# A change to a kernel

A Trainium2 kernel in raw Bass. Each change is traced through the code before it is run; then its result is given, and at the end why.

## The kernel

This version passes the check below. Parts that the changes do not touch are left out, as marked.

~~~python
from contextlib import ExitStack
import numpy as np
import concourse.bass as bass
from concourse import mybir
F32 = mybir.dt.float32
F32R = mybir.dt.float32r
U32 = mybir.dt.uint32
ALU = mybir.AluOpType
ACT = mybir.ActivationFunctionType
AX = mybir.AxisListType
P = 128
IMAGES, SEQ, D = 16, 37, 256
# ... lines 13 to 16 left out
PADDED = TILES * P
LAST = TOKENS - (TILES - 1) * P
HALF = TOKENS // 2
Q_COLS = PADDED + 64
KT = D // P
PK = PATCH_DIM // P
HEADS, HD = 16, 16
HPT = P // HD
# ... lines 25 to 52 left out
WEIGHT_FROM, WEIGHT_COLS = offsets([p for parts in WEIGHTS.values() for p in parts])
WEIGHT_AT, FIRST_COLS = offsets(WEIGHTS["tok"] + WEIGHTS["l0"])
# ... lines 55 to 76 left out
def constants():
# ... lines 78 to 93 left out
    sparse = np.zeros((SEQ, SEQ), f)
    for r in range(SEQ):
        sparse[r, r] = 1
# ... lines 97 to 173 left out
def build(nc, a, out):
    with ExitStack() as ctx:
# ... lines 176 to 190 left out
        ps = ctx.enter_context(nc.psum_tensor("ps", [P, 8, 512], F32))
# ... lines 192 to 196 left out
        xn = sb("xn", [P, TILES, D])
# ... lines 198 to 200 left out
        def weight(name, k=KT):
            at, width = WEIGHT_AT[name]
            return w_sb[:, at:at + width].rearrange("p (k n) -> p k n", k=k)
# ... lines 204 to 206 left out
        def row(name, n=None):
            at, width = ROW_AT[name]
            return row_sb[:, at:at + (n or width)]
        def const(name):
            at, width = CONST_AT[name]
            return const_sb[:, at:at + width]
# ... lines 213 to 218 left out
        def stay_awake(pe, count, bank=1):
            for _ in range(count):
                pe.matmul(ps[:, bank, 0:P], ident, ident, start=True, stop=True)
# ... lines 222 to 259 left out
        def latents_of(w):
            def follow(pe, t):
                if t == 0:
                    pe.wait_ge(loaded["mla"], 16)
                for k in range(KT):
                    pe.matmul(ps[:, 4 + t // 4, (t % 4) * P:(t % 4 + 1) * P], w[:, k, :], x_fm[:, k, t * P:(t + 1) * P],
                              start=(k == 0), stop=(k == KT - 1))
            return follow
        def norm_parts(src, dst, rms=False, scale=None, follow=None):
# ... lines 269 to 299 left out
            def tensor(pe):
# ... lines 301 to 310 left out
                stay_awake(pe, 5)
# ... lines 312 to 321 left out
            def scalar(act):
                for t in range(TILES):
                    act.wait_ge(norm["turned"], TILES * n + t + 1)
                    c = slice(t * P, (t + 1) * P)
                    if scale is None:
# ... lines 327 to 329 left out
                    for k in range(KT):
                        mv = act.activation(x_fm[:, k, c], ps[:, t % 4, k * P:(k + 1) * P], ACT.Copy, scale=col(scale, k))
                    mv.then_inc(norm["copied"], 1)
            return vector, gpsimd, tensor, scalar
        def load(sp, layer):
            parts = WEIGHTS[layer]
            to, at = WEIGHT_AT[parts[0][0]][0], WEIGHT_FROM[parts[0][0]][0]
            width = sum(WEIGHT_FROM[parts[-1][0]]) - at
            sp.dma_start(w_sb[:, to:to + width], a["weights"][:, at:at + width]).then_inc(loaded[layer], 16)
# ... lines 339 to 342 left out
        def fetch(sp, name, width, e, u):
            sp.dma_start(expert_w[0][:, u, 0:width], a[name][bass.ds(e, 1), :, :].rearrange("e p n -> p (e n)"))\
                .then_inc(s_w[u], 16)
        def tokens():
            with ExitStack() as st:
# ... lines 348 to 359 left out
                vector, gpsimd, tensor, scalar = norm_parts(h, xn, follow=values_of("l0", value_terms("l0_v")))
                ON_ACT = 4
                tok_w = weight("tok_w", PK)
# ... lines 363 to 373 left out
                with nc.Block() as block:
                    @block.sync
                    def _(sp):
                        sp.dma_start(w_sb[:, w_at:w_at + half_w], a["weights"][:, w_from:w_from + half_w])\
                            .then_inc(loaded["tok"], 16)
                        for t in range(TILES):
                            patches(sp, t, t % 2 == 0)
                        sp.wait_ge(s_pat[3], 16)
                        sp.wait_ge(s_fm[3], 16)
                        load(sp, "l0")
                        sp.dma_start(row_sb[:, FIRST_ROW:], a["rows"][:, FIRST_ROW:]
                                     .broadcast_to([P, ROW_COLS - FIRST_ROW])).then_inc(loaded["rows"], 16)
                        sp.wait_ge(loaded["l0"], 16)
                        load(sp, "l1")
                    @block.scalar
                    def _(act):
# ... lines 390 to 407 left out
                        for k in range(ON_ACT):
                            act.activation(tok_ws[:, k, :], tok_w[:, k, :], ACT.Copy, scale=col("ln1_g", k))\
# ... lines 410 to 418 left out
                    def _(pool):
# ... lines 420 to 435 left out
                        pool.tensor_tensor(row("cls"), row("cls"), row("cls_pos"), ALU.add).then_inc(s_cls, 1)
# ... lines 437 to 440 left out
                        for g, (t0, t1) in enumerate(GROUPS):
# ... lines 442 to 445 left out
                            group_power(pool, stat_bufs["affine"], GROUPS[g], False, s_rstd2)
                            pool.wait_ge(s_rstd2, 2 * g + 1)
                            r = stat_bufs["affine"][3][:, t0:t1]
# ... lines 449 to 451 left out
                    def _(pe):
# ... lines 453 to 469 left out
                        stay_awake(pe, 6, 2)
# ... lines 471 to 491 left out
                        stay_awake(pe, 14)
                        tensor(pe)
                    @block.vector
                    def _(dve):
                        link, signal, wait, count = ordered(dve, s_chain)
                        _, mv, ve, _ = stat_bufs["norm"]
                        stats2, mv2, ve2, r2 = stat_bufs["affine"]
                        def fix(t):
                            if t == 0:
                                dve.wait_ge(s_cls, 1)
                            link(dve.tensor_scalar(fixed[:, t, :], row("ln2_b"), const("is_patch")[:, t:t + 1], None,
                                                   ALU.mult))
                            dve.scalar_tensor_tensor(out=fixed[:, t, :], in0=row("cls"), scalar=const("is_cls")[:, t:t + 1],
                                                     in1=fixed[:, t, :], op0=ALU.mult, op1=ALU.add).then_inc(s_fix, 1)
                        def first(g):
# ... lines 507 to 516 left out
                            for t in range(t0, t1):
                                signal(dve.scalar_tensor_tensor(out=h[:, t, :], in0=z[t], scalar=mv2[:, t, 0:1],
                                                                in1=row("ln2_g"), op0=ALU.subtract, op1=ALU.mult))
# ... lines 520 to 543 left out
        def affine_first(dve, link, signal, wait, x, s_mm, s_var, gain, value, g):
            bufs = stat_bufs["affine"]
# ... lines 546 to 579 left out
        def attend(tag, placed, later, ctx_fm, q_fm, k_fm, eq_fm=None, ek_fm=None, mask=None, mask_op=None, scale=1.0, then=None):
            second = eq_fm is not None
            NMM = 2 if second else 1
            SETS = 1 if second else 2
# ... lines 584 to 589 left out
            v_bd, _, s_placed, _, place = placed
            with ExitStack() as st:
                k_bd = sb(f"{tag}_k_bd", [P, IMAGES, NMM, KT, QUAD, SEQ], where=st)
                if second:
# ... lines 594 to 599 left out
                e_sc = sb(f"{tag}_e_sc", [P, HEADS, SEQ], where=st) if second else None
# ... lines 601 to 603 left out
                p_left = sb(f"{tag}_p_left", [P, BLOCKS, IMAGES * STRIDE], where=st)
                recip = sb(f"{tag}_recip", [P, 2, HEADS], where=st)
                ctx_tm = sb(f"{tag}_ctx_tm", [P, 2, HEADS, HD], where=st)
                s_kbd, s_kbd_v, s_scores, s_read, s_soft, s_shift, s_probs, s_pt, s_pfm, s_av, s_ctx, s_ct, s_ctfm, s_norm, \
                    s_pad, s_end, s_clear_p, s_none, s_left, s_kbd_a = (sem(f"{tag}_{n}", st) for n in (
                        "kbd", "kbd_v", "scores", "read", "soft", "shift", "probs", "pt", "pfm", "av", "ctx", "ct", "ctfm",
# ... lines 610 to 617 stand in the diff
                by_pool = [builds(n)[ON_DVE[n]:] for n in range(BUNCH)]
                def bunch(n):
                    return n if n < REST else n - 1
                def made(parts, n):
                    return sum(len(p) for p in parts[0:n + 1])
                def bank(n, m):
                    return 2 * m if second else 2 * (n % 2)
                def keys(eng, b, m):
                    src = (k_fm, ek_fm)[m][:, :, b * SEQ:(b + 1) * SEQ]
                    return eng.tensor_tensor(k_bd[:, b, m, :, :, :],
                                             spread(src, "p k (o j) -> p k o j", [P, KT, QUAD, SEQ], o=1), hm, ALU.mult)
                def act_keys(act, n, m):
                    src = (k_fm, ek_fm)[m][:, :, 4 * n * SEQ:4 * (n + 1) * SEQ].rearrange("p k (b j) -> p b k j", j=SEQ)
                    for o in range(QUAD):
                        act.activation(k_bd[:, 4 * n:4 * n + 4, m, :, o, :], src, ACT.Copy,
                                       scale=const("headmask4")[:, o:o + 1]).then_inc(s_kbd_a, 1)
# ... lines 634 to 640 left out
                with nc.Block() as block:
                    @block.sync
                    def _(sp):
                        place(sp, later)
                        if then is not None:
                            then(sp)
                    @block.gpsimd
                    def _(pool):
                        for n in range(BUNCH):
                            for b, m in by_pool[n]:
                                keys(pool, b, m).then_inc(s_kbd, 1)
                            if n == 0:
                                pool.memset(probs[:, :, HEADS * SEQ:], 0.0).then_inc(s_pad, 1)
                        pool.memset(p_left[:, :, :], 0.0).then_inc(s_clear_p, 1)
                        pool.memset(ctx_fm[:, :, TOKENS:], 0.0).then_inc(s_end, 1)
# ... lines 656 to 668 stand in the diff
                                act.wait_ge(s_pt, e + 1)
                                if e >= 2 and e != REST:
                                    act.wait_ge(s_av, e - 1)
                                if e == REST:
                                    act.wait_ge(s_clear_p, 1)
                                for b0, b1 in ((0, 4), (4, BLOCKS)):
# ... lines 675 to 683 left out
                            if 0 <= n - 3:
# ... lines 685 to 687 left out
                                if e != REST:
                                    dst = ctx_fm[:, :, 4 * bunch(e) * SEQ:4 * (bunch(e) + 1) * SEQ]
# ... lines 690 to 692 left out
                                else:
                                    dst = ctx_fm[:, :, 0:TOKENS].rearrange("p k (b j) -> p k b j", j=SEQ)[:, :, :, WIDE:SEQ]
                                    act.activation(dst, src.rearrange("p (k b r) -> p k b r", k=KT, b=IMAGES)[:, :, :, 0:LEFT],
                                                   ACT.Copy).then_inc(s_ctfm, 1)
                            if n < STEPS:
# ... lines 698 to 700 left out
                                act.activation(probs[:, n % 2, 0:HEADS * SEQ],
                                               shifted[:, n % 2, :, :].rearrange("p h j -> p (h j)"),
                                               ACT.Exp, scale=scale).then_inc(s_probs, 1)
                    @block.tensor
                    def _(pe):
# ... lines 706 to 717 left out
                        def contexts(e):
                            pe.wait_ge(s_ctx, e + 1)
                            if e >= 1:
                                pe.wait_ge(s_ctfm, e)
                            for k in range(KT):
                                mm = pe.transpose(ps[:, 7, k * P:(k + 1) * P],
# ... lines 724 to 732 stand in the diff
                                    if (bunch(n), NMM - 1) in by_act:
                                        pe.wait_ge(s_kbd_a, QUAD * (by_act.index((bunch(n), NMM - 1)) + 1))
                                else:
                                    pe.wait_ge(s_kbd, made(by_pool, BUNCH - 1))
                                    pe.wait_ge(s_kbd_a, QUAD * len(by_act))
                                    pe.wait_ge(s_left, NMM)
# ... lines 739 to 754 left out
                                mm.then_inc(s_scores, 1)
                            if n == STEPS:
                                pe.wait_ge(s_read, STEPS)
                                pe.wait_ge(s_pfm, 2 * REST + 2)
                                rest_values(range(0, BLOCKS // 2))
                            if 0 <= n - 1 < STEPS:
# ... lines 761 to 769 stand in the diff
                                mm.then_inc(s_pt, 1)
                            if n == STEPS:
                                rest_values(range(BLOCKS // 2, BLOCKS)).then_inc(s_av, 1)
                            if 0 <= n - 3 < REST:
                                contexts(n - 3)
                            if 0 <= n - 2 < STEPS and n - 2 != REST:
                                e = n - 2
# ... lines 777 to 791 left out
                        stay_awake(pe, 3)
                        contexts(STEPS - 1)
                        stay_awake(pe, 4)
                    @block.vector
                    def _(dve):
# ... lines 797 to 806 left out
                        for n in range(STEPS + 2):
                            if n < STEPS:
                                u = n % 2
                                own_mask = mask[:, SEQ:] if n == REST else mask[:, 0:SEQ]
# ... lines 811 to 813 left out
                                if n >= 2:
                                    dve.wait_ge(s_probs, n - 1)
                                if second:
# ... lines 817 to 819 left out
                                else:
                                    dve.tensor_tensor(raw, scores(n, 0), mask4, mask_op).then_inc(s_read, 1)
# ... lines 822 to 839 left out
        def project(tag, layer, jobs, v_terms, v_bias=None, v_tm=None, pads=(), between=None, prepare=None, then=None, layers=(), made=True):
# ... lines 841 to 849 left out
            with ExitStack() as st:
# ... lines 851 to 859 left out
                with nc.Block() as block:
                    @block.tensor
                    def _(pe):
# ... lines 863 to 884 left out
                        if rot:
                            pe.wait_ge(s_vout, TILES)
                            stay_awake(pe, 4 if swap is False else 14, 7)
                    @block.vector
                    def _(dve):
# ... lines 890 to 912 left out
                        for i, ((_, _, dst, bias, _, _), half) in enumerate(units):
# ... lines 914 to 930 left out
                            elif slot % 2:
                                dve.wait_ge(s_unit, i + 1)
                                dst, src = dst[:, c0:c0 + HALF], ps[:, slot, 0:HALF]
                                if bias is None:
                                    dve.tensor_copy(dst, src).then_inc(s_free[slot], 1)
                                else:
                                    dve.tensor_scalar(dst, src, bias, None, ALU.add).then_inc(s_free[slot], 1)
                            other_stage("dve", dve, i)
                    @block.scalar
                    def _(act):
                        if not rot:
                            for i, ((_, _, dst, bias, _, _), half) in enumerate(units):
                                slot, c0 = i % slots, half * HALF
                                if slot % 2 == 0:
                                    act.wait_ge(s_unit, i + 1)
                                    act.activation(dst[:, c0:c0 + HALF], ps[:, slot, 0:HALF], ACT.Identity,
                                                   bias=0.0 if bias is None else bias).then_inc(s_free[slot], 1)
                                other_stage("act", act, i)
                        if swap:
                            for i in range(len(units)):
                                slot = i % slots
                                act.wait_ge(s_t, i + 1)
                                if i >= 2:
                                    act.wait_ge(s_free[(i - 2) % slots], (i - 2) // slots + 1)
                                for low, high in ((0, 64), (64, 0)):
                                    act.activation(swapped[low:low + 64, i % 2, :], ps[high:high + 64, slot, 0:HALF],
                                                   ACT.Copy).then_inc(s_swap, 1)
                    @block.gpsimd
                    def _(pool):
                        for p in pads:
                            pool.memset(p, 0.0).then_inc(s_pads, 1)
                        if prepare is not None:
                            prepare(pool)
                        if rot:
                            for i, ((_, _, dst, _, _, _), half) in enumerate(units[:-1]):
                                c0 = half * HALF
                                pool.wait_ge(s_t, i + 1)
                                pool.wait_ge(s_free[i % slots], i // slots + 1)
                                pool.tensor_tensor(dst[:, c0:c0 + HALF], t1[:, i % RING, :], t2[:, i % RING, :],
                                                   ALU.add).then_inc(s_sum, 1)
                        for i in range(len(units)):
                            other_stage("pool", pool, i)
                    @block.sync
                    def _(sp):
                        if own_v:
                            for t in range(TILES):
                                sp.wait_ge(s_vout, t + 1)
                                sp.dma_start(v_dram[t * P:(t + 1) * P, :], v_tm[:, t, :]).then_inc(s_vd, 16)
                            sp.wait_ge(s_vd, 16 * TILES)
                        other_stage("sp", sp, 0)
                        if then is not None:
                            then(sp)
                        for name in layers:
                            load(sp, name)
        def plain(w_name, dst, bias=None):
            w = weight(w_name)
            return [([(w[:, k, m * P:(m + 1) * P], x_fm[:, k, :]) for k in range(KT)], None, dst[:, m, :],
# ... lines 988 to 1000 stand in the diff
                            for k in range(KT):
                                mm = pe.matmul(ps[:, 4 + t // 2, (t % 2) * D:(t % 2 + 1) * D],
                                               ctx_fm[:, k, t * P:(t + 1) * P],
                                               weight(w_name)[:, k, :], start=(k == 0), stop=(k == KT - 1))
                            if t % 2 or t == TILES - 1:
                                mm.then_inc(s_mm, 1)
                        if two:
                            stay_awake(pe, 26)
                        tensor(pe)
                    @block.scalar
                    def _(act):
                        scalar(act)
                    @block.gpsimd
                    def _(pool):
                        if bias is not None:
                            for t in range(TILES):
                                pool.tensor_tensor(target[:, t, :], target[:, t, :], bias, ALU.add)\
                                    .then_inc(s_bias, 1)
                        if affine is not None:
                            for t in range(TILES):
                                pool.tensor_tensor(h[:, t, :], h[:, t, :], affine[1], ALU.add).then_inc(s_off, 1)
                        if two:
                            for g, tiles in enumerate(GROUPS):
                                pool.wait_ge(s_var, g + 1)
                                group_power(pool, stat_bufs["affine"], tiles, False, s_rstd)
                        gpsimd(pool)
                    @block.vector
                    def _(dve):
                        link, signal, wait, count = ordered(dve, s_add)
                        def value(t):
                            if bias is not None:
                                dve.wait_ge(s_bias, t + 1)
                            return dve.tensor_tensor(target[:, t, :], ps[:, 4 + t // 2, (t % 2) * D:(t % 2 + 1) * D],
                                                     target[:, t, :], ALU.add)
                        def ready(dve, g):
# ... lines 1036 to 1039 left out
                            else:
# ... lines 1041 to 1044 left out
                                _, mv, _, r = stat_bufs["affine"]
                                if affine is not None:
                                    dve.wait_ge(s_off, TILES)
                                for t in range(*GROUPS[g]):
                                    if affine is not None:
                                        signal(dve.scalar_tensor_tensor(
                                            out=h[:, t, :], in0=target[:, t, :], scalar=r[:, t:t + 1],
                                            in1=h[:, t, :], op0=ALU.mult, op1=ALU.add))
                                    else:
                                        signal(dve.tensor_scalar(to[:, t, :], target[:, t, :], mv[:, t, 0:1],
                                                                 r[:, t:t + 1], ALU.subtract, ALU.mult))
                            wait()
                        def first(g):
                            affine_first(dve, link, signal, wait, target, s_mm, s_var,
                                         None if affine is None else affine[0], value, g)
# ... lines 1060 to 1062 left out
        def mix_values(st, v_fm, v_tm):
# ... lines 1064 to 1075 left out
            def tensor(pe, i):
                if i == 3:
                    for t in range(TILES):
                        for k in range(KT):
                            mm = pe.matmul(ps[:, 4, t * 32:(t + 1) * 32], x_fm[:, k, t * P:(t + 1) * P],
                                           weight("l0_ampph")[:, k, :], start=(k == 0), stop=(k == KT - 1))
                    mm.then_inc(s_ap, 1)
                t = i - FIRST
                if 0 <= t < TILES:
                    if t >= 3:
                        pe.wait_ge(s_sup, t - 2)
                    for k in range(KT):
                        mm = pe.matmul(ps[:, 5 + t % 3, k * D:(k + 1) * D], v_fm[:, k, t * P:(t + 1) * P],
                                       weight("l0_mix")[:, k, :], start=True, stop=True)
                    mm.then_inc(s_mm, 1)
            def scalar(act, i):
                if i == 4:
# ... lines 1093 to 1096 left out
                    act.activation(sn[:, :, :], ph[:, :, :], ACT.Sin, scale=PI).then_inc(s_act, 1)
                    act.activation(hs[:, :, :], ph[:, :, :], ACT.Sin, scale=PI / 2).then_inc(s_act, 1)
            def vector(dve, i):
                if i == 3:
# ... lines 1101 to 1103 left out
                    link(dve.tensor_tensor(
                        ap_[:, :, :], ps[:, 4, 0:TILES * 32].rearrange("p (t n) -> p t n", t=TILES),
                        spread(row("l0_ampphb"), "p (a n) -> p a n", [P, TILES, 32], a=1), ALU.add))
# ... lines 1107 to 1117 left out
                if 0 <= t < TILES:
# ... lines 1119 to 1123 left out
                    link(dve.tensor_tensor(bank, bank, row("l0_mixb"), ALU.add))
# ... lines 1125 to 1145 left out
        def attend_wide(replica, ctx_fm, q_fm, k_fm, scale):
            pairs = IMAGES // 2
            units = pairs * KT
            with ExitStack() as st:
# ... lines 1150 to 1155 left out
                s_scores, s_chain, s_probs, s_pt, s_pfm, s_av, s_ctx, s_ct, s_ctfm, s_total = (
                    sem(f"l1_{n}", st) for n in ("scores", "chain", "probs", "pt", "pfm", "av", "ctx",
                                                 "ct", "ctfm", "total"))
                with nc.Block() as block:
                    @block.tensor
                    def _(pe):
                        for q in range(2):
                            for p in range(4 * q, 4 * q + 4):
                                for hd in range(KT):
                                    for s in range(2):
                                        c = (2 * p + s) * SEQ
                                        mm = pe.matmul(
                                            ps[64 * s:64 * s + 64, q, ((p % 4) * 2 + hd) * SEQ:((p % 4) * 2 + hd + 1) * SEQ],
                                            q_fm[:, hd, c:c + 64], k_fm[:, hd, c:c + SEQ], start=True, stop=True)
                            mm.then_inc(s_scores, 1)
                        for b in range(4):
                            if b in (0, 2):
                                stay_awake(pe, 3, 7)
                            pe.wait_ge(s_probs, b // 2 + 1)
# ... lines 1175 to 1199 left out
                        stay_awake(pe, 5, 6)
                    @block.vector
                    def _(dve):
                        link, signal, wait, count = ordered(dve, s_chain)
                        for q in range(2):
                            dve.wait_ge(s_scores, q + 1)
                            sc = ps[:, q, 0:8 * SEQ].rearrange("p (n j) -> p n j", j=SEQ)
                            link(dve.tensor_tensor(sc, sc, spread(const("causal")[:, 2 * SEQ:], "p (a j) -> p a j",
                                                                        [P, 8, SEQ], a=1), ALU.add))
                            link(dve.tensor_reduce(top[:, q, :], sc, AX.X, ALU.max))
                            signal(dve.tensor_tensor(shifted[:, q, :, :], sc,
                                                           spread(top[:, q, :], "p (n o) -> p n o", [P, 8, SEQ], o=1),
                                                           ALU.subtract))
                        for q in range(2):
                            dve.wait_ge(s_probs, q + 1)
                            signal(dve.tensor_reduce(total[:, 8 * q:8 * q + 8], shifted[:, q, :, :], AX.X, ALU.add))
                        wait()
                        link(dve.reciprocal(total[:, :], total[:, :]))
                        for b in range(4):
                            dve.wait_ge(s_av, b + 1)
                            dve.tensor_tensor(
                                ctx_tm[0:PAIR, 2 * b:2 * b + 2, :].rearrange("p a (h d) -> p (a h) d", h=KT),
                                ps[0:PAIR, (6 + b) % 8, :].rearrange("p (n d) -> p n d", n=4),
                                spread(total[0:PAIR, 4 * b:4 * b + 4], "p (n o) -> p n o", [PAIR, 4, P], o=1),
                                ALU.mult).then_inc(s_ctx, 1)
                    @block.scalar
                    def _(act):
                        for q in range(2):
                            act.wait_ge(s_chain, 3 * (q + 1))
                            act.activation(shifted[:, q, :, :], shifted[:, q, :, :], ACT.Exp, scale=scale)\
                                .then_inc(s_probs, 1)
                        for b in range(4):
                            act.wait_ge(s_pt, b + 1)
                            act.activation(p_fm[0:SEQ, 4 * b:4 * b + 4, :],
                                           ps[0:SEQ, 2 + b, :].rearrange("p (n r) -> p n r", n=4)[:, :, 0:PAIR],
                                           ACT.Copy).then_inc(s_pfm, 1)
                        for b in range(4):
                            act.wait_ge(s_ct, b + 1)
                            for p in range(2):
                                src = ps[:, 2 + b, p * 2 * P:(p + 1) * 2 * P].rearrange("p (k s j) -> p k s j", k=KT, s=2)
                                c = (2 * b + p) * 2 * SEQ
                                act.activation(ctx_fm[:, :, c:c + 2 * SEQ].rearrange("p k (s j) -> p k s j", s=2),
                                               src[:, :, :, 0:SEQ], ACT.Copy).then_inc(s_ctfm, 1)
        def placed_across(where):
# ... lines 1244 to 1247 left out
            ON_DVE, PIECE = 24, 2
            s_placed = [sem(f"l3a_placed{i}", where) for i in range(len(parts))]
            def clear(pool):
                pool.memset(v_bd[:, 0:8, :, :, 0:HD], 0.0).then_inc(s_clear, 1)
                pool.memset(v_bd[:, 8:ON_DVE, :, :, 0:HD], 0.0).then_inc(s_clear, 1)
# ... lines 1253 to 1255 left out
            def clear_piece(dve, i):
                b0 = ON_DVE + i * PIECE
                dve.memset(v_bd[:, b0:b0 + PIECE, :, :, 0:HD], 0.0).then_inc(s_clear_v, 1)
            def place(sp, which):
                src = v_dram[0:TOKENS, :].rearrange("(s b) (k h d) -> s b k h d", b=SEQ, k=KT, h=HPT)
                for part in which:
                    b0, b1 = parts[part]
                    sp.wait_ge(s_clear, min(part + 1, 2))
                    if part == 2:
                        sp.wait_ge(s_clear_v, (4 * groups - ON_DVE) // PIECE)
# ... lines 1266 to 1270 left out
        def attend_across(placed, ctx_fm, q_fm, k_fm, scale):
# ... lines 1272 to 1274 left out
            v_bd, s_clear, s_placed, _, place, _, s_clear_v = placed
            with ExitStack() as st:
# ... lines 1277 to 1284 left out
                s_stage, s_kbd, s_kbd_v, s_scores, s_shift, s_probs, s_pt, s_pfm, s_av, s_ctx, \
# ... lines 1286 to 1292 left out
                def block_diagonal(eng, n, u, c):
                    src = k_fm[:, :, bass.ds(n * 4 + c, TOKENS)]
                    src = src.rearrange("p k (s b) -> p k b s", b=SEQ)[:, :, 0:1, :]
                    return eng.tensor_tensor(k_bd[:, u, c, :, :, :], src.broadcast_to([P, KT, HPT, S]), hm, ALU.mult)
                with nc.Block() as block:
                    @block.sync
                    def _(sp):
                        place(sp, (1, 2))
                        fetch_l3(sp)
                    @block.gpsimd
                    def _(pool):
                        def step(n, u, r, has):
                            if not has(n):
                                return
                            if has(n - 2):
                                pool.wait_ge(s_scores, n - 1)
                            for c in range(AT_FIRST if isinstance(n, int) and n == 0 else ON_POOL):
                                block_diagonal(pool, n, u, c).then_inc(s_kbd, 1)
                        pipeline(pool, groups, 0, step)
                    @block.scalar
                    def _(act):
                        act.preload_act_table(ACT.Exp)
                        act.sem_inc(s_ctfm, 1)
                        def stage(n, u):
                            act.activation(q_st[:, u, :, :, 0:S], positions(q_fm, n), ACT.Copy).then_inc(s_stage, 1)
                        def step(n, u, r, has):
# ... lines 1319 to 1335 left out
                            if has(n):
                                act.wait_ge(s_shift, n + 1)
                                act.activation(probs[:, u, :], shifted[:, u, :, :].rearrange("p h j -> p (h j)"),
                                               ACT.Exp, scale=scale).then_inc(s_probs, 1)
                        pipeline(act, groups, 2, step)
                    @block.tensor
                    def _(pe):
                        def step(n, u, r, has):
                            v = 1 - u
                            if has(n - 1):
                                pe.wait_ge(s_probs, n)
# ... lines 1347 to 1429 left out
                    def _(act):
                        act.activation(lat[:, 0:512], ps[:, 4, 0:512], ACT.Copy).then_inc(s_cp, 1)
                    @block.vector
                    def _(dve):
                        dve.tensor_copy(lat[:, 512:TOKENS], ps[:, 5, 0:TOKENS - 512]).then_inc(s_cp, 1)
                    @block.gpsimd
                    def _(pool):
                        pool.memset(lat[:, TOKENS:], 0.0).then_inc(s_cp, 1)
# ... lines 1438 to 1450 left out
        def tiled_experts(tag, w_in, E, top, widths, router, bias=None, clipped=False, down_b=None,
# ... lines 1452 to 1466 left out
            with ExitStack() as st:
# ... lines 1468 to 1545 left out
                with nc.Block() as block:
# ... lines 1547 to 1731 left out
                    def _(act):
# ... lines 1733 to 1746 left out
                        def copy_x(n):
# ... lines 1748 to 1754 left out
                            for k in range(KT):
                                act.activation(xg_fm[:, n % 2, k, :], ps[:, 2 + n % 2, k * P:(k + 1) * P], ACT.Copy,
                                               scale=col(x_scale, k)).then_inc(s_xfm, 1)
                        if dense is None:
                            copy_x(0)
                        for n in range(S + NT + 1):
# ... lines 1761 to 1763 left out
                            if n < NT and clipped:
# ... lines 1765 to 1770 left out
                                for m in range(MT):
                                    c = bias_at + MT + m
                                    act.activation(up_sb[:, n % 2, m * P:(m + 1) * P], ps[:, 1, m * P:(m + 1) * P],
                                                   ACT.Identity, bias=ring[:, n % RING, c:c + 1]).then_inc(s_upb, 1)
# ... lines 1775 to 2018 left out
        def column_experts(tag, held, w_in, E, top, H, R, gu_by, dn_by, after, ahead=(), bias=None, dense=None, source=None,
# ... lines 2020 to 2036 left out
            with ExitStack() as st:
# ... lines 2038 to 2123 left out
                with nc.Block() as block:
                    @block.sync
                    def _(sp):
                        sp.dma_start(x_dram.rearrange("(t p) d -> p t d", p=P), source[:, :, :]).then_inc(s_xd, 16)
                        for name in ahead:
                            load(sp, name)
                        sp.wait_ge(s_expert, 1)
                        for n in range(NS if mine["sp"][0] else 0):
                            if n >= 2:
                                sp.wait_ge(s_up, S + n - 1)
                            for c in mine["sp"][0]:
                                e = held_by(sp, n, c)
                                sp.dma_start(own_gu[:, c - 1, n % 2, :],
                                             a[w_in][bass.ds(e + first, 1), :, 0:GU].rearrange("e p n -> p (e n)"))\
                                    .then_inc(s_gu[c][n % 2], 16)
                        bring_back(sp, range(0, TILES, 2))
# ... lines 2140 to 2175 left out
                    def _(pe):
# ... lines 2177 to 2213 left out
                        for n in range(N + 2):
                            r = n - S
                            if n < N:
# ... lines 2217 to 2221 left out
                                for which, (_, wide, s_made, s_free) in enumerate(parts):
                                    if n >= 2:
                                        pe.wait_ge(s_free, n - 1)
                                    to = made_at(n, which)
# ... lines 2226 to 2289 left out
                    def _(act):
# ... lines 2291 to 2303 left out
                        def copy_x(n):
# ... lines 2305 to 2311 left out
                            for k in range(KT if S else 0):
                                act.activation(xg_fm[:, n % 2, k, :], src[:, k * P:(k + 1) * P], ACT.Copy,
                                               scale=col(x_scale, k)).then_inc(s_xfm, 1)
# ... lines 2315 to 2504 left out
        def chunked_experts():
# ... lines 2506 to 2516 left out
            with ExitStack() as st:
# ... lines 2518 to 2544 left out
                s_mm, s_chain, s_tables, s_zero, s_chosen, s_cnt, s_in, s_marks, s_hits, s_sums, s_rows, s_to, s_xd, s_e, s_idx = (
                    sem(f"l3r_{n}", st) for n in ("mm", "chain", "tables", "zero", "chosen", "cnt", "in", "marks", "hits",
                                                  "sums", "rows", "to", "xd", "e", "idx"))
# ... lines 2548 to 2569 left out
                with nc.Block() as block:
                    @block.sync
                    def _(sp):
                        def fetch_expert(n):
                            w, s_here, _ = w_slot(n)
                            sp.dma_start(w[:, 0:width], a["l3_experts"][n, :, :]).then_inc(s_here, 16)
                        sp.dma_start(x_dram.rearrange("(t p) d -> p t d", p=P), xn[:, :, :]).then_inc(s_xd, 16)
                        for n in range(2, E):
                            if n >= RING:
                                sp.wait_ge(s_down, 2 * (n - RING + 1))
                            fetch_expert(n)
                        finish(sp, range(0, TILES, 2))
                        sp.wait_ge(s_out, 16 * TILES)
                    @block.tensor
                    def _(pe):
                        stay_awake(pe, 12)
# ... lines 2586 to 2595 left out
                        stay_awake(pe, 16)
# ... lines 2597 to 2605 left out
                        stay_awake(pe, 10)
# ... lines 2607 to 2655 left out
                        stay_awake(pe, 28)
# ... lines 2657 to 2664 left out
                    def _(act):
                        for i, table in enumerate(("before", "ones")):
                            act.activation(tables[:, i, :], const(table), ACT.Copy).then_inc(s_tables, 1)
                        act.wait_ge(s_idx, 1)
                        act.activation(share[:, 1, :], share[:, 1, :], ACT.Exp).then_inc(s_e, 1)
                        act.preload_act_table(ACT.Gelu)
                        for e in range(E):
                            for j in range(MT // 2):
                                act.wait_ge(s_up, e * 4 + j + 1)
                                if e >= 2 and j == 0:
                                    act.wait_ge(s_down, 2 * (e - 1))
                                act.activation(hid[:, e % 2, 2 * j:2 * j + 2, :].rearrange("p i c -> p (i c)"),
                                               ps[:, 1 + j, 0:2 * CHUNK], ACT.Gelu).then_inc(s_hid, 1)
                        finish(act, range(1, TILES, 2))
                    @block.vector
                    def _(dve):
# ... lines 2681 to 2684 left out
                        rank = ranks("l3", st, link, signal, dve, lg[:, :, :], E)
# ... lines 2686 to 2811 left out
        def fetch_l3(sp):
            for u in range(2):
                fetch(sp, "l3_experts", l3_width, u, u)
        tokens()
        with ExitStack() as st:
            q_fm, eq_fm, ek_fm = (sb(f"l0_{n}", [P, KT, Q_COLS], where=st) for n in ("q_fm", "eq_fm", "ek_fm"))
            k_fm = sb("l0_k_fm", [P, KT, PADDED], where=st)
            placed = placed_values("l0a", st)
            with ExitStack() as st2:
# ... lines 2821 to 2823 left out
                project("l0p", "l0", plain("l0_v", v_fm, "l0_bv") + plain("l0_q", q_fm, "l0_bq")
                        + plain("l0_k", k_fm, "l0_bk") + plain("l0_eq", eq_fm, "l0_beq")
                        + plain("l0_ek", ek_fm, "l0_bek"), value_terms("l0_v"), row("l0_bv"), v_tm,
                        pads=(q_fm[:, :, TOKENS:], eq_fm[:, :, TOKENS:], ek_fm[:, :, TOKENS:], v_fm[:, :, TOKENS:]), between=mixing,
                        prepare=placed[3])
            ctx_fm = sb("l0_ctx_fm", [P, KT, PADDED], where=st)
            attend("l0a", placed, range(HEADS), ctx_fm, q_fm, k_fm, eq_fm, ek_fm, mask=const("decay"), scale=0.25)
            project_out("l0o", ctx_fm, "l0_o", row("l0_bo"), xn, (h, xn, False, None, logits_of(weight("l0_router"))), affine=(row("l0_ln_g"), row("l0_ln_b")))
        at = WEIGHT_AT["l0_down_b"][0]
        tiled_experts("l0e", "l0_experts", L0_E, L0_TOP, (P, P), weight("l0_router"), row("l0_rb"), clipped=True,
                      down_b=w_sb[0:L0_E, at:at + D], after="l1")
        recycle()
        with ExitStack() as st1:
# ... lines 2837 to 2841 left out
            with ExitStack() as st:
                q_fm, k_fm, ctx_fm = (sb(f"l1_{n}", [P, KT, PADDED], where=st) for n in ("q_fm", "k_fm", "ctx_fm"))
                jobs = []
                for w, dst in (("l1_q", q_fm), ("l1_k", k_fm)):
                    for terms, _, d, _, _, _ in plain(w, dst):
                        jobs.append((terms, "swap", d, None, const("cos1"), const("sin1")))
                v_img, s_vimg = sb("l1_v_img", [P, IMAGES, D], where=st), sem("l1_vimg", st)
                project("l1p", "l1", jobs, value_terms("l1_v"), pads=(q_fm[:, :, TOKENS:], ctx_fm[:, :, TOKENS:]),
                        then=bring_l1)
                attend_wide((v_img, s_vimg), ctx_fm, q_fm, k_fm, 1.0 / P)
                project_out("l1o", ctx_fm, "l1_o", None, h, (h, xn, False, None, logits_of(weight("l1_router"))))
            column_experts("l1e", (l1_w, s_l1w, 16), "l1_experts", L1_E, 2, L1_HID, 32, ('dve', 'dve', 'sp'), ('dve', 'dve', 'act'), after="l2",
                           ahead=("l2", "mla"), diag_in=w_sb[:, FIRST_COLS:])
# ... lines 2855 to 2861 stand in the diff
            q_fm = sb("l2_q_fm", [P, KT, Q_COLS], where=st)
            k_fm, ctx_fm = (sb(f"l2_{n}", [P, KT, PADDED], where=st) for n in ("k_fm", "ctx_fm"))
# ... lines 2864 to 2873 stand in the diff
            k_fm, ctx_fm = (sb(f"mla_{n}", [P, KT, PADDED], where=st) for n in ("k_fm", "ctx_fm"))
            placed = placed_values("mlaa", st)
            latents("mlal", lat)
            one = {n: weight(f"mla_{n}", 1)[:, 0, :] for n in ("q", "qrot", "k_lat", "v")}
            jobs = []
            for m in range(KT):
                f = slice(m * P, (m + 1) * P)
                jobs.append(([(one["q"][:, f], lat)], [(one["qrot"][:, f], lat)], q_fm[:, m, :], None,
                             const("cos2"), const("sin2")))
                jobs.append(([(one["k_lat"][:, f], lat)] + [(weight("mla_k")[:, k, f], x_fm[:, k, :]) for k in range(KT)],
                             [(weight("mla_krot")[:, k, f], x_fm[:, k, :]) for k in range(KT)], k_fm[:, m, :], None,
                             const("cos2"), const("sin2")))
            project("mlap", "mla", jobs, [(one["v"], lat)], pads=(q_fm[:, :, TOKENS:],), prepare=placed[3], made=False,
                    then=lambda sp: placed[4](sp, range(HPT)))
            attend("mlaa", placed, range(HPT, HEADS), ctx_fm, q_fm, k_fm, mask=const("causal")[:, 0:2 * SEQ], mask_op=ALU.add, scale=0.25)
            project_out("mlao", ctx_fm, "mla_o", None, xn, (xn, x0n, True, "w_ln2", logits_of(weight("mla_router"))))
        column_experts("l2e", (l2_w[:, 1:, :], s_l2w, 16), "l2_experts", L2_E - 1, 2, D, 32, ("dve", "dve", "sp"),
                       ("dve", "dve", "act"), after="l3", bias=row("mla_rb", L2_E - 1),
                       dense=(l2_w[:, 0, :], s_l2w, 16, xn, "w_ln2"), source=x0n)
# ... lines 2893 to 2895 left out
        with ExitStack() as st:
            q_fm = sb("l3_q_fm", [P, KT, Q_COLS], where=st)
            k_fm, ctx_fm = (sb(f"l3_{n}", [P, KT, PADDED], where=st) for n in ("k_fm", "ctx_fm"))
            placed = placed_across(st)
            project("l3p", "l3", plain("l3_q", q_fm, "l3_bq") + plain("l3_k", k_fm, "l3_bk"), value_terms("l3_v"),
                    row("l3_bv"), pads=(q_fm[:, :, TOKENS:], k_fm[:, :, TOKENS:], ctx_fm[:, :, TOKENS:]),
                    prepare=placed[3], then=lambda sp: placed[4](sp, (0,)), between=placed[5])
            attend_across(placed, ctx_fm, q_fm, k_fm, 0.25)
            project_out("l3o", ctx_fm, "l3_o", row("l3_bo"), h, (h, xn, False, None, logits_of(weight("l3_router"))))
# ... lines 2905 to 2915 left out
def layout(i):
# ... lines 2917 to 2943 left out
    w["mla_lat"] = rows_of(np.concatenate([i["L2_ffn_W_qd"], i["L2_ffn_W_kvd"]], 1))
# ... lines 2945 to 2953 left out
    both = np.where(np.arange(D)[None] % HD < 8, qu, qr)
# ... lines 2955 to 2977 left out
    c["w_ln1"], c["w_ln2"] = cols(i["L2_ffn_w_ln1"]), cols(i["L2_ffn_w_ln2"])
# ... lines 2979 to 2981 left out
    r = {"cls": i["L0_tok_cls_token"], "cls_pos": i["L0_tok_cls_pos_embedding"], "tok_b": i["L0_tok_bias"],
# ... lines 2983 to 2985 left out
         "l2_bv": i["L2_attn_bv"], "l2_bo": i["L2_attn_bo"],
# ... lines 2987 to 3023 left out
~~~

## The check

Each version is built for the chip and then run in the instruction-level simulator with its race detector on. The run must end, and the outputs must be finite and agree with the reference within bounds. A version can fail by a data race, a semaphore race, a deadlock, NaN or inf, wrong values, a read of memory that it has not written, or a refusal by the build. The simulator fills memory that was never written with NaN and refuses most reads of bytes that still belong to an earlier tile.

## Change 1, to the kernel above

~~~diff
--- before.py
+++ after.py
@@ -610,8 +610,10 @@
                         "norm", "pad", "end", "clear_p", "none", "left", "kbd_a"))
                 hm = spread(const("headmask4"), "p (a h o) -> p a h o", [P, KT, QUAD, SEQ], a=1, o=1)
                 queries = (q_fm, eq_fm)[:NMM]
-                ON_DVE = (4, 1, 0, 0) if second else (2, 0, 0, 0)
-                by_act = ((2, 1), (3, 1)) if second else ((3, 0),)
+                ON_DVE = (4, 0, 0, 0) if second else (2, 0, 0, 0)
+                by_act = ((1, 1), (2, 1)) if second else ((1, 0),)
+                AHEAD = (10, 16, 8, 0, 0) if second else (10, 12, 8, 0, 0)
+                BETWEEN = (4, 4, 0, 4)
                 def builds(n):
                     return [(4 * n + c, m) for c in range(4) for m in range(NMM) if (n, m) not in by_act]
                 by_dve = [builds(n)[:ON_DVE[n]] for n in range(BUNCH)]
@@ -656,13 +658,13 @@
                     @block.scalar
                     def _(act):
                         act.preload_act_table(ACT.Exp)
+                        for n, m in by_act:
+                            act_keys(act, n, m)
                         for m, fm in enumerate(queries):
                             act.activation(q_left[:, m, :, :], fm[:, :, 0:PADDED], ACT.Copy, scale=0.0).then_inc(s_none, 1)
                         act.wait_ge(s_none, NMM)
                         for m, fm in enumerate(queries):
                             act.activation(own_slots(q_left[:, m, :, :]), last_rows(fm, SLOT), ACT.Copy).then_inc(s_left, 1)
-                        for n, m in by_act:
-                            act_keys(act, n, m)
                         for n in range(STEPS + 3):
                             if 0 <= n - 1 < STEPS:
                                 e = n - 1
@@ -724,9 +726,9 @@
                                                   ctx_tm[:, e % 2, k * HPT:(k + 1) * HPT, :]
                                                   .rearrange("p h d -> p (h d)"), ident)
                             mm.then_inc(s_ct, 1)
-                        stay_awake(pe, 8)
                         for n in range(STEPS + 2):
                             if n < STEPS:
+                                stay_awake(pe, AHEAD[n], 7)
                                 if n != REST:
                                     pe.wait_ge(s_kbd, made(by_pool, bunch(n)))
                                     pe.wait_ge(s_kbd_v, made(by_dve, bunch(n)))
@@ -761,9 +763,11 @@
                                 e = n - 1
                                 if e == 0:
                                     pe.wait_ge(s_pad, 1)
-                                pe.wait_ge(s_probs, e + 1)
                                 if e >= 1:
                                     pe.wait_ge(s_pfm, 2 * e)
+                                if e < len(BETWEEN):
+                                    stay_awake(pe, BETWEEN[e], 5)
+                                pe.wait_ge(s_probs, e + 1)
                                 for b in range(BLOCKS):
                                     mm = pe.transpose(ps[0:K3, 4 + b // 4, (b % 4) * P:(b % 4 + 1) * P],
                                                       probs[:, e % 2, b * K3:(b + 1) * K3], ident)
@@ -988,13 +992,17 @@
                      None if bias is None else col(bias, m), None, None) for m in range(KT)]
         def value_terms(w_name):
             return [(weight(w_name)[:, k, :], x_fm[:, k, :]) for k in range(KT)]
-        def project_out(tag, ctx_fm, w_name, bias, target, norm_args, affine=None, to=None):
+        def project_out(tag, ctx_fm, w_name, bias, target, norm_args, affine=None, to=None, fetch=None):
             two = affine is not None or to is not None
             vector, gpsimd, tensor, scalar = norm_parts(*norm_args)
             with ExitStack() as st:
                 s_mm, s_add, s_bias, s_var, s_rstd, s_off = (
                     sem(f"{tag}_{n}", st) for n in ("omm", "oadd", "obias", "ovar", "orstd", "ooff"))
                 with nc.Block() as block:
+                    @block.sync
+                    def _(sp):
+                        if fetch is not None:
+                            fetch(sp)
                     @block.tensor
                     def _(pe):
                         for t in range(TILES):
@@ -2855,7 +2863,8 @@
         recycle()
         st0 = ExitStack()
         l2_w, s_l2w = sb("l2_w", [P, L2_E, 3 * KT * D], where=st0), sem("l2_w", st0)
-        def bring_l2(sp):
+        def bring_later(sp):
+            load(sp, "l3")
             sp.dma_start(l2_w[:, :, :], a["l2_experts"].rearrange("e p n -> p e n")).then_inc(s_l2w, 16)
         x0n = sb("mla_x0n", [P, TILES, D], where=st0)
         with ExitStack() as st:
@@ -2864,10 +2873,10 @@
             placed = placed_values("l2a", st)
             project("l2p", "l2", plain("l2_q", q_fm, "l2_bq") + plain("l2_k", k_fm, "l2_bk"), value_terms("l2_v"),
                     row("l2_bv"), pads=(q_fm[:, :, TOKENS:],), prepare=placed[3],
-                    then=lambda sp: placed[4](sp, range(6)), layers=("l3",))
-            attend("l2a", placed, range(6, HEADS), ctx_fm, q_fm, k_fm, mask=const("sparse"), mask_op=ALU.mult, scale=0.25,
-                   then=bring_l2)
-            project_out("l2o", ctx_fm, "l2_o", row("l2_bo"), h, (xn, x0n, True, "w_ln1", latents_of(weight("mla_lat"))), to=xn)
+                    then=lambda sp: placed[4](sp, range(6)))
+            attend("l2a", placed, range(6, HEADS), ctx_fm, q_fm, k_fm, mask=const("sparse"), mask_op=ALU.mult, scale=0.25)
+            project_out("l2o", ctx_fm, "l2_o", row("l2_bo"), h, (xn, x0n, True, "w_ln1", latents_of(weight("mla_lat"))), to=xn,
+                        fetch=bring_later)
         with ExitStack() as st:
             lat = sb("mla_lat_fm", [P, PADDED], where=st)
             q_fm = sb("mla_q_fm", [P, KT, Q_COLS], where=st)
~~~

### Trace

1. The diff, hunk by hunk.
 - attend constants: `ON_DVE` and `by_act` redistribute who builds `k_bd`; new tuples `AHEAD` and `BETWEEN`.
 - attend scalar: the `act_keys` loop moves ahead of the `q_left` work (`s_kbd_a`, `s_none`, `s_left`).
 - attend tensor: the opening `stay_awake(pe, 8)` on bank 1 goes; `stay_awake(pe, AHEAD[n], 7)` opens each step.
 - attend tensor, transposes: `stay_awake(pe, BETWEEN[e], 5)` is added, and the `s_probs` wait moves after the `s_pfm` wait.
 - project_out: a `fetch` argument and a sync body.
 - l2: `bring_l2` becomes `bring_later`, which also loads "l3" into `w_sb`; `layers=("l3",)` and `then=bring_l2` go; `fetch=bring_later` is passed.

2. Are all `k_bd` pieces still built exactly once? `builds(n)` drops the (n, m) pairs in `by_act`.
 - With `second`, NMM = 2. n = 0 gives 8: DVE 4, Pool 4. n = 1 loses m = 1: Pool 4. n = 2 loses m = 1: Pool 4. n = 3 gives Pool 8.
 - ACT writes (1,1) and (2,1), four images and QUAD parts each. The total is 4 + 20 + 8 = 32 = 4·4·2.
 - Single: n = 0 is DVE 2 and Pool 2; n = 1 is wholly ACT, so `by_pool[1]` is empty; n = 2 and 3 are Pool 4 each. The total is 2 + 10 + 4 = 16.
 No piece is missing or doubled.

3. Does the PE wait for each builder? It waits `s_kbd` at `made(by_pool, bunch(n))`, cumulatively 4, 8, 12, 20 with `second`, and 2, 2, 6, 10 single. `s_kbd_v` reaches 4 or 2 and stays there.
 The test `(bunch(n), NMM - 1) in by_act` is true for (1,1) and (2,1), with thresholds QUAD·1 and QUAD·2. Single, (1,0) gives QUAD·1. ACT increments `s_kbd_a` in the same order as `by_act`, and each activation adds 1 on completion, QUAD per pair.
 REST waits every Pool and ACT piece; DVE's pieces all belong to n = 0, already awaited. The DVE loop itself is left out, but `by_dve` is derived from the same tuples. The counts agree.

4. Is the earlier `act_keys` safe? It reads `k_fm` or `ek_fm` and `headmask4`, which the Pool's `keys` also reads from the start of the same block, and writes its own `k_bd` slices. Images 4 to 7 and 8 to 11 lie inside the sixteen. `Copy` with a `[P, 1]` scale is the form already used. `q_left` still has its `s_none` wait before `own_slots` is written, and the PE waits `s_left` at REST. ACT waits on no one else here, so no cycle arises.

5. What is REST? `rest_values` at `n == STEPS` waits `s_pfm` ≥ 2·REST + 2, while the transposes of step e are issued at n = e + 1. The passing order needs REST + 1 < STEPS. BUNCH is 4 by the length of `ON_DVE`, and one rest step gives STEPS = 5, matching the five entries of `AHEAD`. `contexts(n - 3)` runs for `n - 3 < REST`, and `contexts(STEPS - 1)` comes last, so REST = 3 fits.

6. Bank 7: can the warm-up matmuls hit an ACT read? Bank 7 holds `contexts`, first called at n = 3 as `contexts(0)`. `AHEAD` is 10, 16 (or 12), 8, 0, 0, so matmuls go to bank 7 only at n = 0, 1, 2, all ahead of that transpose on the PE queue. ACT reads it only after `s_ct`. The Trainium skill's PSUM page states that matmul writes land in issue order, so the warm-up data is overwritten first.
 The value matmuls of e = 0 are issued in n = 2 after `AHEAD[2]`; their bank is left out, but at n = 3 and 4 nothing is added to bank 7. Users from an earlier block are behind the Block boundary. The bank is idle when touched.

7. Bank 5: transposes write `4 + b // 4`. HEADS·SEQ = 592 columns in pieces of 111 gives six blocks, banks 4 and 5, and ACT copies them in the parts (0,4) and (4,BLOCKS). Is bank 5 still being read when `stay_awake(..., 5)` runs?
 - e = 0: nothing has been transposed yet.
 - e = 1: `pe.wait_ge(s_pfm, 2)` comes first, both parts of e = 0.
 - e = 3: the wait is 6, six parts in order.
 - e = 4: `len(BETWEEN)` is 4, so nothing is issued.
 Scores use `bank(n, m)` 0 or 2 and the one after, never 5. The `start=True` clears the bits of bank 5 only, where no accumulation is open. This closes on the moved-up `s_pfm` wait.

8. Does swapping the waits deadlock? At PE step n the wait is `s_pfm` ≥ 2(n − 1), which ACT produces at the beginning of its iteration n − 1; the `s_probs` value n comes from the exp at the end of that same iteration. Both are needed before the transposes in either order, and neither depends on the warm-up. `probs` is still not read before `s_probs`.

9. project_out's sync body: with `fetch` None it issues nothing. The parameter shadows the outer `fetch`, which this function does not call. `tensor`, `scalar` and the others are unaffected.

10. Does the later load of "l3" overwrite weights in use? It formerly landed from the l2 projection onward, while `l2_o`, `mla_lat` and all mla weights were read afterwards. Its columns therefore cannot overlap those in a version that passes. Moving it later only removes overlap with l2's projections.
 The layout of l3's columns is left out, but the former position bounds it. Are there readers before it lands? l3 weights are first named in `project("l3p", "l3", ...)` and perhaps in `after="l3"` of l2e, both past project_out; `loaded["l3"]` still receives 16 once. The waiting lines are not printed.

11. `l2_w` is allocated in `st0`, which spans attend, project_out and mla. It is first read in the l2e `column_experts` with `s_l2w` and threshold 16; one DMA increments it once. Removing `then` leaves attend's `if then is not None` skipped. The DMA shares no bytes with `xn`, `h` or `x0n`.

12. Weighing: the riskiest new access is the bank-5 warm-up, closed by `pe.wait_ge(s_pfm, 2 * e)` before it, followed by the bank-7 warm-up, closed by zeros in `AHEAD` from n = 3. The residue is unprinted waits on `loaded["l3"]`. No fault stands, so a pass is the forecast.

Verdict before the run: it passes the check (chance of passing: 87 in 100).

### Result

The version passed the check. It also gave the right result on a Trainium2 chip.

## Why change 1 passed

A near version failed with a data race:

~~~text
PsumBankConflict: PSUM bank conflict (core 0): Activation READ(ps) and the earlier PE WRITE(ps) both use PSUM bank 5, partitions 0-31, and nothing orders them: the earlier instruction is PE instruction #259 and engine Activation is only synchronized with PE instructions through #251.
Prior Instruction I-877 :  PE Matmult out=[dt.float32@ps_set+2560:[[4096, 128], [1, 128]]] in=[dt.float32@const_sb_set:[[3018, 128], [1, 128]], dt.float32@const_sb_set:[[3018, 128], [1, 128]]] start_tensor_calc=True stop_tensor_calc=True tile_size=(128, 128) tile_position=(0, 0) 
[cut]
~~~

From that version to this one:

~~~diff
--- before.py
+++ after.py
@@ -729,5 +729,5 @@
                         for n in range(STEPS + 2):
                             if n < STEPS:
-                                stay_awake(pe, AHEAD[n], 5)
+                                stay_awake(pe, AHEAD[n], 7)
                                 if n != REST:
                                     pe.wait_ge(s_kbd, made(by_pool, bunch(n)))
~~~

The place that could most easily break is the new warm-up matmuls in PSUM banks that ACT also reads. In the passing version `stay_awake(pe, AHEAD[n], 7)` writes bank 7. `AHEAD` is non-zero only for n = 0, 1, 2, and the first `contexts(n - 3)` comes at n = 3, so these matmuls precede on the PE queue every transpose whose `s_ct` lets ACT read bank 7.

The near version had 5 there. Bank 5 takes the transposes `4 + b // 4`, and ACT copies them out after `s_pt`. At n = 2 the eight warm-ups come after the e = 0 transposes issued in trip n = 1, and before `pe.wait_ge(s_pfm, 2 * e)` for e = 1. ACT's copy waits only on the earlier transposes, so nothing orders it with the warm-ups. The message says so: Activation READ and PE WRITE, bank 5, a 128-column matmul of `const_sb_set` written at element 2560 = 5 · 512 of a partition's 4096, which is the start of bank 5, and ACT synchronized only through #251. The message does not name the loop trip, but #259 is eight past #251, which fits the eight warm-ups of n = 2 that follow the last e = 0 transpose.

The `BETWEEN` warm-ups use bank 5 safely: at e = 0 no transpose has been issued yet, and for e >= 1 the `s_pfm` wait precedes them. The deciding rule, two engines on one bank and quadrant need ordering, stands in the message and the Trainium skill's PSUM page.

The trace in hindsight. The forecast was right. Steps 6 and 7 decided it: step 6 places the bank-7 warm-ups before the first `contexts`, and step 7 puts the `s_pfm` wait before the bank-5 ones. Recounted: 20 Pool + 4 DVE + 8 ACT = 32 and 10 + 2 + 4 = 16, as stated; six blocks of 111 columns give banks 4 and 5, where 111 is inferred as 3 · SEQ because `K3` and `BLOCKS` are not printed.

No step's conclusion is shown false. Step 7 calls the `s_pfm` wait moved up, but the diff leaves its lines in place and moves the `s_probs` wait below it, as step 1 says. Step 6 left open the bank of the e = 0 value matmuls, step 5 inferred STEPS and REST, step 3 the DVE loop, and steps 10 and 11 relied on unprinted waits for `loaded["l3"]` and `s_l2w`. The pass settles those doubts for the checker, and the chip run gave the right result.

To carry over. When warm-up matmuls are added or moved to another PSUM bank, check on each loop trip that the last ACT or Vector access to that bank is awaited before them on the PE queue, or that no such access has yet been released, and that the bank holds no open accumulation and no result still to be read.
